# A change to a kernel

A Trainium2 kernel in raw Bass. Each change is traced through the code before it is run; then its result is given, and at the end why.

## The inputs

From the reference program:

~~~python
kernel_name = 'mk_gnn_preln_d2_gnn_r8_59d5f4'
~~~

The reference program's inputs, by name, type and shape:

~~~text
x: float32 [1250, 512]
src: int32 [21250]
dst: int32 [21250]
edge_type_4: int32 [21250]
L0_gnn_wc: float32 [512, 512]
L0_gnn_wn: float32 [512, 512]
L0_gnn_bias: float32 [512]
L1_gnn_self_W: float32 [512, 512]
L1_gnn_self_b: float32 [512]
L1_gnn_rel_W: float32 [4, 512, 512]
L1_gnn_rel_b: float32 [4, 512]
L1_gnn_ln1_w: float32 [512]
L1_gnn_ln1_b: float32 [512]
L1_gnn_W1: float32 [512, 1024]
L1_gnn_b1: float32 [1024]
L1_gnn_W2: float32 [1024, 512]
L1_gnn_b2: float32 [512]
L1_gnn_ln2_w: float32 [512]
L1_gnn_ln2_b: float32 [512]
~~~

## The kernel

This version passes the check below. Parts that the changes do not touch are left out, as marked.

~~~python
import concourse.bass as bass
from concourse import mybir
from contextlib import ExitStack
def build_gnn(nc, x, src, dst, etype, wc, wn, bias0, self_w, self_b, rel_w, rel_b, ln1_w, ln1_b, w1, b1, w2, b2,
              ln2_w, ln2_b, out):
    fp32, fp16, i32 = mybir.dt.float32, mybir.dt.float16, mybir.dt.int32
    ALU, ACT, AX = mybir.AluOpType, mybir.ActivationFunctionType, mybir.AxisListType
    N, D = x.shape
    E = src.shape[0]
    R = rel_w.shape[0]
    F = w1.shape[1]
    P = 128
    EPS = 1e-5
    BR = 125
    NB = N // BR
    KD, KF = D // P, F // P
    EP = 125
    EC = E // EP
# ... lines 19 to 23 left out
    PAIR = 2 * P
    NP = (E + NB * (PAIR - 1)) // PAIR
    T = 2 * NP
    DONE = [NP * (j + 1) // NB for j in range(NB)]
    assert T % 8 == 0 and T % 4 == 0
    RING = 10
    BATCH = 8
    WIDE = 96
    assert NP <= WIDE and 4 * WIDE <= 512
    SORTS = -(-EC // BATCH)
    ONEHOTS = T // BATCH
    REP = 8
# ... lines 36 to 43 left out
    EARLY = 2
    ALPHA_IN = [b - EARLY for b in range(NB)]
# ... lines 46 to 49 left out
    RANK_B = [1, 2, 3, 4, 6, 7, 9, 11, 12]
    KEYS_B = [86, 88]
# ... lines 52 to 58 left out
    LISTS_C = NP + 1
# ... lines 60 to 84 left out
    W2_ORDER = [j for s in range(NP + 40) for j, f in w2_at(s) if f == KF - 1]
    W1_ORDER = [u for s in range(NP + 40) for u in w1_at(s)]
    W1_AT = {u: n for n, u in enumerate(W1_ORDER)}
    W2_AT = {j: n for n, j in enumerate(W2_ORDER)}
    assert W2_ORDER == list(range(NB))
    SPLIT_C = [2, 6, 10, 14]
    NORM_AT = {("h1", j): j for j in range(NB)}
    for s in range(NP + 40):
        for j in slots_at(s, -1):
# ... lines 94 to 103 stand in the diff
        TRU["x1", j] = len(TRU)
    MMU_A, MMU_B, MMU_S, MMU_C = NB, 2 * NB, 2 * NB + NB * R, 2 * NB + NB * (R + 1)
    AHEAD = 3
    SELF_IN = [j - AHEAD for j in range(NB)]
    beta_table = nc.dram_tensor("beta_table", [N, 2 * D], fp16, kind="Internal").ap()
    message_table = nc.dram_tensor("message_table", [N, R * 2 * D], fp16, kind="Internal").ap()
    tables = [beta_table, message_table.rearrange("n (r d) -> (n r) d", r=R)]
    ctx = ExitStack()
    with ctx:
        def sb(name, shape, dt=fp32):
            return ctx.enter_context(nc.sbuf_tensor(name, shape, dt))
        def ps(name, shape, dt=fp32):
            return ctx.enter_context(nc.psum_tensor(name, shape, dt))
        def sem(name):
            return ctx.enter_context(nc.semaphore(name))
        def words(shape, dt):
# ... lines 120 to 122 left out
            return -(-(n * (2 if dt == fp16 else 4)) // 32) * 8
        def zone(name, *uses):
            got, most = [], 0
            for use in uses:
                with ExitStack() as stack:
                    got += [stack.enter_context(nc.sbuf_tensor(n, s, d)) for n, s, d in use]
                most = max(most, sum(words(s, d) for _, s, d in use))
            sb(name, [P, most])
            return got
        CW = D + 2
# ... lines 133 to 139 stand in the diff
        ACC = [ACC0, ACC1]
        def h1T(j, part):
            return ACC0[:, j, :].bitcast(fp16)[:, part * KD * BR:(part + 1) * KD * BR]
        REL_W, wn_raw, wc_raw, WN_P, p2_rep, W1_P, W2_P = zone(
            "zone_weights", [("REL_W", [P, R, 2, KD, D], fp16)],
            [("wn_raw", [P, KD, D], fp32), ("wc_raw", [P, KD, D], fp32), ("WN_P", [P, 2, KD, D], fp16),
             ("p2_rep", [EP, EC, REP], fp16)],
            [("W1_P", [P, 2, KD, F], fp16), ("W2_P", [P, 2, KF, D], fp16)])
        SELF_W, beta_out, bias_raw, xq = zone("zone_self", [("SELF_W", [P, 2, KD, D], fp16)],
                                    [("beta_out", [P, 3, 2 * D], fp16), ("bias_raw", [R + 2, D], fp32)], [("xq", [P, 4, D], fp32)])
        raws = [sb("raw", [P, KD * D]), raw1, raw2]
        h0T, msg_out, GP, gl = zone("zone_h0T", [("h0T", [P, 2, NB, KD * BR], fp16)],
                                    [("msg_out", [P, 2, R, 2 * D], fp16)],
                                    [("GP", [P, 2, 2, KF, 2 * BR], fp16), ("gl", [P, 4, 2 * BR], fp32)])
        WC_P, h1, xT = zone("zone_h1", [("WC_P", [P, 2, KD, D], fp16)],
                                 [("h1", [P, 2, D], fp32)],
# ... lines 156 to 177 stand in the diff
        ln1_sb = sb("ln1_sb", [P, 2, KD])
        junk = sb("junk", [P, KF])
        b1_sum = sb("b1_sum", [P, 1])
        ident = sb("ident", [P, P])
        iota16 = sb("iota16", [P, PAIR], fp16)
        iota_f = sb("iota_f", [P, P])
        index_p = sb("index_p", [P, 1])
        zeros16 = sb("zeros16", [P, 4 * WIDE], fp16)
        ones16 = sb("ones16", [P, P], fp16)
        upper16 = sb("upper16", [P, P], fp16)
        twos = sb("twos", [P, P])
        sel_at = sb("sel_at", [P, 2])
        last = sb("last", [EP, NB + 1], fp16)
        counts16 = sb("counts16", [EP, NB], fp16)
        total_i = sb("total_i", [P, NB], i32)
# ... lines 193 to 199 stand in the diff
        tp = sb("tp", [P, NT])
        bsq = sb("bsq", [R + 2, 1])
        t_f = sb("t_f", [P, NT])
        t_q = sb("t_q", [P, NT], i32)
        s_e = sb("s_e", [P, 2, NT], i32)
        s_i = sb("s_i", [P, 2, NT], i32)
# ... lines 206 to 218 left out
        perm_ps = ps("perm_ps", [P, 512])
        mm = [ps(f"mm{n}", [P, 512]) for n in range(2)]
        tr = ps("tr", [P, 512])
        edges_in = sem("edges_in")
        x_in = [sem(f"x_in{c}") for c in range(2)]
        wn_in, wc_in, bias_in, small_in, ln_in = (sem(n) for n in ("wn_in", "wc_in", "bias_in", "small_in", "ln_in"))
# ... lines 225 to 231 stand in the diff
        sums_made, scales_made = sem("sums_made"), sem("scales_made")
        mean0, var0, pow0, rstd0 = (sem(n) for n in ("mean0", "var0", "pow0", "rstd0"))
        var_ready, rstd_made = sem("var_ready"), sem("rstd_made")
        sums0 = sem("sums0")
# ... lines 236 to 242 left out
        lists_ready, perm_free = sem("lists_ready"), sem("perm_free")
# ... lines 244 to 267 left out
        def _(sp):
            for n, e in enumerate((src, dst, etype)):
                for lo, hi in ((0, 112), (112, EP)):
                    sp.dma_start(edges[lo:hi, n, :], e[lo * EC:hi * EC].rearrange("(p j) -> p j", j=EC)
# ... lines 272 to 307 left out
            for j in range(NB):
                sp.wait_ge(keys_made, 1)
# ... lines 310 to 318 left out
                if j == NB - 2:
                    sp.wait_ge(sorted_, 2)
                    for v, to in ((ln1_w, LN1W), (ln1_b, LN1B), (ln2_w, LN2W), (b2, B2), (ln2_b, LN2B)):
                        sp.dma_start(to[:, :], v.partition_broadcast(P)).then_inc(ln_in, 16)
# ... lines 323 to 325 left out
            for j in range(NB):
                sp.wait_ge(keys_made, 2)
                at = sp.value_load(ids[0:1, 1, j:j + 1], min_val=0, max_val=NB - 1)
                sp.wait_ge(y_ready, j + 1)
                for lo, hi in SPLITS:
                    sp.dma_start(outb[lo:hi, bass.ds(at, 1), :], ob[lo:hi, j % 2, :].unsqueeze(1)
# ... lines 332 to 335 left out
        def _(pool):
# ... lines 337 to 340 left out
                nc.gpsimd.tensor_tensor(rstd[0:BR, s:s + 1], var[0:BR, s:s + 1], minus_half[0:BR, 0:1], ALU.pow
                                        ).then_inc(rstd_made, 1)
            nc.gpsimd.iota(iota_f[:, :], [[1, P]], base=0, channel_multiplier=0, allow_small_or_imprecise_dtypes=True)
            nc.gpsimd.iota(index_p[:, :], [[0, 1]], base=0, channel_multiplier=1, allow_small_or_imprecise_dtypes=True
# ... lines 345 to 350 stand in the diff
            nc.gpsimd.memset(tp[:, :], 0.0).then_inc(consts, 1)
            for c, (a, b) in enumerate(XCUT):
                pool.wait_ge(var0, c + 1)
                nc.gpsimd.tensor_tensor(lnsum[0:BR, 3, a:b], lnsum[0:BR, 2, a:b], minus_half[0:BR, 0:b - a], ALU.pow
                                        ).then_inc(pow0, 1)
            pool.wait_ge(placed, 1)
            for b in range(NB):
                nc.gpsimd.memset(ACC0[0:BR, b, :], 0.0).then_inc(acc_clear, 1)
            for l in range(2):
                pool.wait_ge(lists_ready, l + 1)
# ... lines 361 to 366 left out
                def gather(t):
                    n = l * T + t
# ... lines 369 to 375 left out
                for i in range(NP + (TAIL, 40)[l]):
                    for t in range(2 * (i + LEAD), min(2 * (i + LEAD) + 2, T)):
# ... lines 378 to 384 left out
        def _(act):
            steps = [0]
            def done(ins):
                ins.then_inc(act_step, 1)
                steps[0] += 1
                act.wait_ge(act_step, steps[0])
            def square_sum(of, to):
                return nc.scalar.activation(of, of, ACT.Square, accum_out=to)
            def seg_scales(l, n):
# ... lines 394 to 396 left out
                for c in range(min(BY_ACT[l][n], EC - n * BATCH)):
                    col = n * BATCH + c
                    ins = nc.scalar.activation(paid[0:EP, n % 2, c, 1, :], tileh[0:EP, c, :], ACT.Copy,
                                               scale=pay2[:, l, col:col + 1])
                ins.then_inc(paid_2, 1)
            def reps(l):
                act.wait_ge(reps_wanted, l + 1)
                nc.scalar.copy(p1_rep[:, :, :], p116[:, :].unsqueeze(2).to_broadcast([EP, EC, REP])
# ... lines 405 to 446 left out
            def raw_sum(n, to):
                q = RAWS[n]
                act.wait_ge(raw_in[q], 16 * (RAW_USE[n] + 1))
                square_sum(raws[q][:, :], to).then_inc(raw_free[q], 1)
            for n in range(SORTS):
# ... lines 452 to 471 left out
                if n == SUMS_A[R]:
                    act.wait_ge(raw_free[0], R + 1)
                    act.sem_inc(sums_made, 1)
                if n == SCALE_B + 4:
                    act.wait_ge(scales_made, 2)
                    nc.scalar.activation(BIAS[0:R + 2, :], bias_raw[:, :], ACT.Copy, scale=K[0:R + 2, K_BIAS:K_BIAS + 1]
# ... lines 478 to 483 stand in the diff
                nc.scalar.activation(h1T(j, 0), tr[:, 0:KD * BR], ACT.Copy, scale=HS).then_inc(hT_high, 1)
            for i in range(NP + TAIL):
                if i in SPLIT_B:
                    q = SPLIT_B.index(i)
# ... lines 488 to 493 left out
                            act.wait_ge(beta_stored[s], 32 * len(range(s, NB, 3)))
                    act.wait_ge(raw_in[RAWS[n]], 16 * (RAW_USE[n] + 1))
                    to = REL_W[:, q, 0] if q < R else SELF_W[:, 0]
                    nc.scalar.activation(to, raws[RAWS[n]][:, :].rearrange("p (k n) -> p k n", k=KD), ACT.Copy,
# ... lines 498 to 503 stand in the diff
                    if n == 13:
                        act.wait_ge(raw_free[0], RAW_USE[n] + 1)
                        act.sem_inc(sums_made, 1)
                if i == 22:
                    act.wait_ge(raw_free[1], 1)
                    act.wait_ge(raw_free[2], 1)
                if 22 <= i < 22 + NB:
                    nc.scalar.activation(ACC1[0:BR, i - 22, :], zeros16[0:BR, 0:1].to_broadcast([BR, CW]), ACT.Copy
                                         ).then_inc(acc_clear, 1)
                for j in slots_at(i, LAG):
                    act.wait_ge(rstd_made, j + 1)
                    if j >= 2:
                        act.wait_ge(tr_ready, TRU["h1", j - 2] + 1)
# ... lines 517 to 533 left out
            def self_sum(j):
# ... lines 535 to 539 left out
                act.sem_inc(mm_free, 1)
            for j in range(AHEAD):
                self_sum(j)
            for i in range(NP + 40):
# ... lines 544 to 546 left out
                if i in SPLIT_C:
# ... lines 548 to 554 left out
                    if q < 2:
                        to, k = W1_P[:, 0, 2 * h:2 * h + 2], W1C
                        ins = nc.scalar.activation(to, raw[:, :].rearrange("p (k n) -> p k n", k=2), ACT.Copy,
                                                   scale=S[:, k:k + 1])
                    else:
                        to, k = W2_P[:, 0, 4 * h:4 * h + 4], W2C
                        ins = nc.scalar.activation(to, raw[:, :].rearrange("p (k n) -> p k n", k=4), ACT.Copy,
                                                   scale=S[:, k:k + 1])
                    ins.then_inc(w_high, 1)
                for j in slots_at(i, TRANS + 1):
                    g, a = GROUP_OF[j]
                    act.wait_ge(tr_ready, TRU["x1", j] + 1)
                    if g >= 2 and a == 0:
                        act.wait_ge(mm_ready, MMU_C + W1_AT[g - 2, KF - 1] + 1)
                    nc.scalar.activation(xT[:, g % 2, 0, :, a * BR:(a + 1) * BR],
                                         tr[:, 0:KD * BR].rearrange("p (k n) -> p k n", k=KD), ACT.Copy,
# ... lines 571 to 585 left out
        def _(dve):
            steps = [0]
            def mark(ins):
                ins.then_inc(dve_step, 1)
                steps[0] += 1
                return steps[0]
            def settle():
                dve.wait_ge(dve_step, steps[0])
            def done(ins):
                mark(ins)
                settle()
            V = nc.vector
            def rank_blocks(l):
                seg, other = edges[:, l, :], edges[:, 1 - l, :]
                mark(V.tensor_scalar(ia[:, :], seg, MAGIC, None, ALU.mult))
                V.tensor_scalar(p116[:, :], other, 1.0, None, ALU.add).then_inc(reps_wanted, 1)
                settle()
                done(V.tensor_scalar(ib[:, :], ia[:, :], SHIFT, None, ALU.logical_shift_right))
                done(V.tensor_copy(blk16[:, :], ib[:, :]))
                mark(V.scalar_tensor_tensor(out=segf[:, :], in0=blk16[:, :], scalar=float(-BR), in1=seg, op0=ALU.mult,
                                            op1=ALU.add))
            def rank_masks(l):
                settle()
                for k in range(NB):
                    mark(V.tensor_scalar(mask[l][:, k, :], blk16[:, :], float(k), None, ALU.is_equal))
                if l == 0:
                    done(V.tensor_scalar(pay2[:, l, :], segf[:, :], 1.0, None, ALU.add))
                    mark(V.tensor_copy(p2_rep[:, :, :], pay2[:, l, :].unsqueeze(2).to_broadcast([EP, EC, REP])))
                else:
                    done(V.scalar_tensor_tensor(out=pay2[:, l, :], in0=edges[:, 2, :], scalar=float(1 << TYPE_AT),
                                                in1=segf[:, :], op0=ALU.mult, op1=ALU.add))
                    mark(V.tensor_scalar(pay2[:, l, :], pay2[:, l, :], 1.0, None, ALU.add))
                settle()
            def rank_scan(l):
                done(V.tensor_tensor_scan(seen[l][:, :, :].rearrange("p k j -> p (k j)"),
                                          ones16[0:EP, 0:1].to_broadcast([EP, NB * EC]),
                                          mask[l][:, :, :].rearrange("p k j -> p (k j)"), 0.0, ALU.mult, ALU.add))
                done(V.tensor_copy(last[:, 1:NB + 1], seen[l][:, :, EC - 1]))
                V.tensor_tensor(counts16[:, :], last[:, 1:NB + 1], last[:, 0:NB], ALU.subtract).then_inc(counts_made, 1)
            def rank_order(l):
                dve.wait_ge(tr_ready, TRU[f"rank{l}"] + 1)
                below, total = tr[0:EP, 0:NB], tr[:, NB:2 * NB]
                n, v, at = npairs[:, l, :], order[:, l, :], start[:, l, :]
                done(V.tensor_scalar(total_i[:, :], total, float(PAIR - 1), None, ALU.add))
                done(V.tensor_scalar(total_i[:, :], total_i[:, :], 8, None, ALU.logical_shift_right))
                done(V.tensor_copy(n, total_i[:, :]))
                done(V.scalar_tensor_tensor(out=v, in0=n, scalar=16.0, in1=iota_f[:, 0:NB], op0=ALU.mult, op1=ALU.add))
                others = [P, NB, NB]
                done(V.tensor_tensor(less[:, :, :], v.unsqueeze(1).to_broadcast(others),
                                     v.unsqueeze(2).to_broadcast(others), ALU.is_lt))
                done(V.tensor_tensor(lessn[:, :, :], less[:, :, :], n.unsqueeze(1).to_broadcast(others), ALU.mult))
                done(V.tensor_reduce(at, lessn[:, :, :], AX.X, ALU.add))
                done(V.scalar_tensor_tensor(out=place_at[0:EP, l, :], in0=at[0:EP], scalar=float(PAIR), in1=below,
                                            op0=ALU.mult, op1=ALU.add))
                V.sem_inc(tr_free, 1)
                done(V.scalar_tensor_tensor(out=place_at[0:EP, l, :], in0=place_at[0:EP, l, :], scalar=-1.0,
                                            in1=last[:, 0:NB], op0=ALU.add, op1=ALU.subtract))
            def rank_places(l, ks):
                for k in ks:
                    mark(V.scalar_tensor_tensor(out=place[l][:, k, :], in0=seen[l][:, k, :],
                                                scalar=place_at[0:EP, l, k:k + 1], in1=mask[l][:, k, :], op0=ALU.add,
                                                op1=ALU.mult))
            def rank_sum(l):
                settle()
                p = place[l]
                done(V.tensor_tensor(p[:, 0:5, :], p[:, 0:5, :], p[:, 5:10, :], ALU.add))
                done(V.tensor_tensor(p[:, 5:7, :], p[:, 0:2, :], p[:, 2:4, :], ALU.add))
                done(V.tensor_tensor(p[:, 7, :], p[:, 5, :], p[:, 6, :], ALU.add))
                done(V.tensor_tensor(ia[:, :], p[:, 7, :], p[:, 4, :], ALU.add))
                if l == 0:
                    V.sem_inc(placed, 1)
# ... lines 657 to 672 stand in the diff
                done(V.tensor_tensor(lessn[0:1, :, :], less[0:1, :, :],
                                     iota_f[0:1, 0:NB].unsqueeze(1).to_broadcast([1, NB, NB]), ALU.mult))
                done(V.tensor_reduce(ids_f[:, l, :], lessn[0:1, :, :], AX.X, ALU.add))
                done(V.tensor_copy(ids[:, l, :], ids_f[:, l, :]))
                if l:
                    done(V.tensor_tensor(lessn[0:1, :, :], less[0:1, :, :],
                                         slot[0:1, 0, :].unsqueeze(1).to_broadcast([1, NB, NB]), ALU.mult))
                    done(V.tensor_reduce(ids_f[:, 2, :], lessn[0:1, :, :], AX.X, ALU.add))
                    done(V.tensor_copy(ids[:, 2, :], ids_f[:, 2, :]))
                V.sem_inc(keys_made, 1)
            def sort_onehots(l, n):
                cols = min(BATCH, EC - n * BATCH)
                c = slice(n * BATCH, n * BATCH + cols)
                b = n % 2
                def wide(rep, width):
                    return rep[:, c, :].unsqueeze(2).to_broadcast([EP, cols, width // REP, REP])
                def numbers(width):
                    return iota16[0:EP, 0:width].rearrange("p (a r) -> p a r", r=REP).unsqueeze(1).to_broadcast(
                        [EP, cols, width // REP, REP])
                def made(t):
                    return t.rearrange("p c (a r) -> p c a r", r=REP)
                if n >= 2:
# ... lines 695 to 700 stand in the diff
                    dve.wait_ge(paid_1, l * SORTS + n)
                    if ACT_PAID[l * SORTS + n]:
                        dve.wait_ge(paid_2, ACT_PAID[l * SORTS + n])
                V.tensor_tensor(tiles, numbers(WIDE), wide(tile_rep, WIDE), ALU.is_equal).then_inc(tile_made, 1)
                dve.wait_ge(tile_made, l * SORTS + n + 1)
                a = BY_ACT[l][n]
                if cols > a:
                    V.tensor_tensor(made(paid[0:EP, b, a:cols, 1, :]), tiles[:, a:], wide(p2_rep, WIDE)[:, a:], ALU.mult)
                V.tensor_tensor(made(paid[0:EP, b, 0:cols, 0, :]), tiles, wide(p1_rep, WIDE), ALU.mult
                                ).then_inc(paid_1, 1)
            def sorted_lists():
                by_pair = perm_ps[:, 0:4 * WIDE].rearrange("p (f h w) -> p h w f", f=2, h=2)
                return by_pair[:, 0, 0:NP, :], by_pair[:, 1, 0:NP, :]
            def pairs_of(tiles):
                return tiles.rearrange("p (w f) -> p w f", f=2)
            def lists(l):
                dve.wait_ge(sorted_, l + 1)
                p1, p2 = sorted_lists()
                if l == 0:
                    done(V.tensor_scalar(pairs_of(gidx[:, 0, :]), p1, -1.0, 0.0, ALU.add, ALU.max))
                    V.sem_inc(lists_ready, 1)
                else:
                    done(V.tensor_scalar(pairs_of(pay_i[:, 2, :]), p1, -1.0, 0.0, ALU.add, ALU.max))
                    mark(V.tensor_scalar(pay_i[:, 2, :], pay_i[:, 2, :], R, None, ALU.mult))
                    done(V.tensor_copy(pairs_of(pay_i[:, 0, :]), p2))
                    mark(V.tensor_scalar(pay_i[:, 1, :], pay_i[:, 0, :], TYPE_AT, None, ALU.logical_shift_right))
                    done(V.tensor_scalar(pay_i[:, 0, :], pay_i[:, 0, :], 2 ** TYPE_AT - 1, None, ALU.bitwise_and))
# ... lines 728 to 743 stand in the diff
            key_regs = [dve.alloc_register(f"key{u}") for u in range(4)]
            keys = [None] * 4
            def add_pair(l, i):
                if i % 4 == 0:
                    dve.load(key_regs, key_row[0:1, l, i:i + 4])
                    keys[:] = [dve.snap(r, min_val=0, max_val=NB - 1) for r in key_regs]
                n = l * NP + i
                dve.wait_ge(tile_done, 2 * (n + 1))
                dve.wait_ge(added, n)
                a = ACC[l][0:BR, bass.ds(keys[i % 4], 1), 0:D + 1]
                V.tensor_tensor(a, a, pair[n % 2][0:BR, 0:D + 1].unsqueeze(1), ALU.add).then_inc(added, 1)
# ... lines 755 to 758 left out
            def moments(of, s):
                done(V.bn_stats(stats[0:BR, s, :], of))
                done(V.bn_aggr(mv[0:BR, s, :], stats[0:BR, s, :]))
                mark(V.tensor_scalar(negmu[0:BR, s:s + 1], mv[0:BR, s, 0:1], -1.0, None, ALU.mult))
                V.tensor_scalar(var[0:BR, s:s + 1], mv[0:BR, s, 1:2], EPS, None, ALU.add).then_inc(var_ready, 1)
            def scales(a, b, name):
                dve.wait_ge(tr_ready, TRU[name] + 1)
                w = slice(a, b)
                done(V.tensor_copy(t_f[:, w], tr[:, 32:32 + b - a]))
                V.sem_inc(tr_free, 1)
# ... lines 769 to 771 left out
                done(V.tensor_scalar(t_q[:, w], t_f[:, w].bitcast(i32), 24, None, ALU.logical_shift_right))
                mark(V.tensor_scalar(s_e[:, 0, w], t_q[:, w], -1, 205, ALU.mult, ALU.add))
# ... lines 774 to 780 left out
            V.sem_inc(cleared, 1)
            dve.wait_ge(consts, 2)
            mark(V.tensor_scalar(upper16[:, :], iota_f[:, :], index_p[:, 0:1], None, ALU.is_gt))
            mark(V.tensor_scalar(ident[:, :], iota_f[:, :], index_p[:, 0:1], None, ALU.is_equal))
            done(V.tensor_scalar(sel_at[:, 0:1], index_p[:, :], 32.0, -32.0, ALU.is_ge, ALU.mult))
            done(V.tensor_tensor(sel_at[:, 1:2], sel_at[:, 0:1], index_p[:, :], ALU.add))
            done(V.tensor_scalar(SEL[:, :, :], iota16[:, 0:R + 2].unsqueeze(2).to_broadcast([P, R + 2, BR]),
                                 sel_at[:, 1:2], HS, ALU.is_equal, ALU.mult))
            V.sem_inc(cleared, 1)
# ... lines 790 to 794 left out
            scales(WN, WC, "scale_a")
            done(V.tensor_scalar(const(K_WN), RS[:, WN:WN + 1], 32.0, None, ALU.mult))
            V.sem_inc(scales_made, 1)
# ... lines 798 to 815 left out
            rank_tiles(0)
# ... lines 817 to 826 left out
            def weight_low(n, of, to, high, k):
                dve.wait_ge(w_high, n)
                return V.scalar_tensor_tensor(out=to, in0=of, scalar=S[0:to.shape[0], k:k + 1], in1=high, op0=ALU.mult,
                                              op1=ALU.subtract)
            for n in range(SORTS):
# ... lines 832 to 845 left out
                if n == SCALE_B:
                    dve.wait_ge(sums_made, 2)
                    done(V.tensor_scalar(tp[:, SELF:SELF + 1], tp[:, SELF:SELF + 1], float(KD + 1), None, ALU.add))
                    V.scalar_tensor_tensor(out=tp[0:R + 2, WC:W1C], in0=ident[0:R + 2, 0:R + 2], scalar=bsq[:, :],
                                           in1=tp[0:R + 2, WC:W1C], op0=ALU.mult, op1=ALU.add).then_inc(sums_made, 1)
                if n == SCALE_B + 3:
                    scales(WC, W1C, "scale_b")
                    mark(V.tensor_scalar(const(K_WC), RS[:, WC:WC + 1], 1.0 / HS, None, ALU.mult))
                    done(V.tensor_reduce(const(K_MIN), S[:, REL:SELF], AX.X, ALU.min))
                    mark(V.tensor_scalar(const(K_SELF), RS[:, SELF:SELF + 1], 1.0 / HS, None, ALU.mult))
                    mark(V.tensor_scalar(K[:, K_REL:K_REL + R], RS[:, REL:SELF], const(K_MIN), TO_TABLE, ALU.mult,
                                         ALU.mult))
                    done(V.reciprocal(const(K_MSG), const(K_MIN)))
                    mark(V.tensor_scalar(const(K_MSG), const(K_MSG), 32.0, None, ALU.mult))
                    done(V.tensor_tensor(sq6[:, :], S[0:R + 2, WC:W1C], ident[0:R + 2, 0:R + 2], ALU.mult))
                    done(V.tensor_reduce(K[0:R + 2, K_BIAS:K_BIAS + 1], sq6[:, :], AX.X, ALU.add))
                    V.sem_inc(scales_made, 1)
            def add_alpha(b):
                u = MMU_A + b
                dve.wait_ge(mm_ready, u + 1)
# ... lines 866 to 880 stand in the diff
            for i in range(NP + TAIL):
                if i % 4 == 0 and 4 <= i < NP - 4:
                    onehots(0, i // 4 + 1)
                for b in range(EARLY, NB):
                    if ALPHA_IN[b] + 1 == i:
                        add_alpha(b)
                if i < NP:
                    add_pair(0, i)
                for j in slots_at(i, -1):
# ... lines 890 to 897 left out
                    done(V.scalar_tensor_tensor(out=a.unsqueeze(1), in0=a.unsqueeze(1), scalar=inv[0:BR, j:j + 1],
# ... lines 899 to 902 left out
                    V.tensor_copy(XA[0:BR, at, :], a.unsqueeze(1)).then_inc(x_kept, 1)
                for q in range(R + 1):
                    if SPLIT_B[q] + 1 == i:
                        to = REL_W[:, q] if q < R else SELF_W[:, :]
                        n = 5 + q
                        weight_low(4 + q, raws[RAWS[n]][:, :].rearrange("p (k n) -> p k n", k=KD), to[:, 1],
                                   to[:, 0], REL + q).then_inc(w_low, 1)
                        dve.wait_ge(w_low, 4 + q)
                        V.sem_inc(raw_free[RAWS[n]], 1)
                if i == SELF_PLUS:
                    dve.wait_ge(raw_in[RAWS[5 + R]], 16 * (RAW_USE[5 + R] + 1))
                    for k in range(KD):
                        d = raws[RAWS[5 + R]][:, k * D + k * P:k * D + (k + 1) * P]
                        ins = V.tensor_tensor(d, d, ident[:, :], ALU.add)
                        if k == KD - 1:
                            ins.then_inc(self_plus, 1)
                        else:
                            mark(ins)
                if i == RANK_B[0]:
                    rank_blocks(1)
                if i == RANK_B[1]:
                    rank_masks(1)
                if i == RANK_B[2]:
                    rank_scan(1)
                if i == RANK_B[4]:
                    rank_order(1)
                if i == RANK_B[5]:
                    rank_places(1, range(5))
                if i == RANK_B[6]:
                    rank_places(1, range(5, NB))
                if i == RANK_B[7]:
# ... lines 934 to 945 stand in the diff
                    settle()
                    V.tensor_tensor(tp[:, W1C:W1C + 1], tp[:, W1C:W1C + 1], b1_sum[:, :], ALU.add).then_inc(sums_made, 1)
                if i == SCALE_C:
                    scales(W1C, NT, "scale_c")
                    mark(V.tensor_scalar(const(K_X), S[:, LNW:LNW + 1], 2.0 ** -5, None, ALU.mult))
                    done(V.tensor_tensor(const(K_PRE), RS[:, LNW:LNW + 1], RS[:, W1C:W1C + 1], ALU.mult))
                    mark(V.tensor_scalar(const(K_PRE), const(K_PRE), 2.0 ** 5, None, ALU.mult))
# ... lines 953 to 956 left out
                    V.sem_inc(scales_made, 1)
                for j in slots_at(i, TRANS + 1):
                    dve.wait_ge(hT_high, j + 1)
                    V.scalar_tensor_tensor(out=h1T(j, 1), in0=tr[:, 0:KD * BR], scalar=HS, in1=h1T(j, 0), op0=ALU.mult,
                                           op1=ALU.subtract).then_inc(hT_low, 1)
                    dve.wait_ge(hT_low, j + 1)
                    V.sem_inc(tr_free, 1)
                if i == LISTS_C:
                    lists(1)
                    seg_reps(1)
# ... lines 967 to 969 left out
                for j, m in units_at(i):
# ... lines 971 to 977 left out
                    V.sem_inc(mm_free, 1)
# ... lines 979 to 982 left out
            def second_norm(j):
                dve.wait_ge(w2_ready, j + 1)
                done(V.scalar_tensor_tensor(out=xq[0:BR, j % 4, :], in0=perm_ps[0:BR, :],
                                            scalar=K[0:BR, K_OUT:K_OUT + 1], in1=xq[0:BR, j % 4, :], op0=ALU.mult,
                                            op1=ALU.add))
                V.sem_inc(w2_free, 1)
                v = xq[0:BR, j % 4, :]
                moments(v, 2 + j % 2)
                mark(V.scalar_tensor_tensor(out=v, in0=v, scalar=mv[0:BR, 2 + j % 2, 0:1], in1=LN2W[0:BR, :],
                                            op0=ALU.subtract, op1=ALU.mult))
            def output(j):
# ... lines 994 to 999 left out
                done(V.scalar_tensor_tensor(out=v, in0=v, scalar=rstd[0:BR, 2 + j % 2:3 + j % 2], in1=LN2B[0:BR, :],
                                            op0=ALU.mult, op1=ALU.add))
                V.tensor_tensor(ob[0:BR, j % 2, :].unsqueeze(1), v.unsqueeze(1), XA[0:BR, at, :], ALU.add
                                ).then_inc(y_ready, 1)
            for i in range(NP + 40):
                if i % 4 == 0 and 4 <= i < NP - 4:
# ... lines 1006 to 1013 left out
                if i < NP:
                    add_pair(1, i)
                for j in slots_at(i, -1):
                    dve.wait_ge(added, NP + DONE[j])
# ... lines 1018 to 1025 left out
                    done(V.scalar_tensor_tensor(out=v.unsqueeze(1), in0=ACC1[0:BR, j, 0:D].unsqueeze(1),
# ... lines 1027 to 1029 left out
                    mark(V.scalar_tensor_tensor(out=v, in0=v, scalar=mv[0:BR, j % 2, 0:1], in1=LN1W[0:BR, :],
                                                op0=ALU.subtract, op1=ALU.mult))
                for j in slots_at(i, LAG):
# ... lines 1033 to 1035 left out
                    V.scalar_tensor_tensor(out=v, in0=v, scalar=rstd[0:BR, j % 2:j % 2 + 1], in1=LN1B[0:BR, :],
                                           op0=ALU.mult, op1=ALU.add).then_inc(x1_made, 1)
                for q in range(4):
                    if SPLIT_C[q] + 1 == i:
                        n = 14 + q
                        h = q % 2
                        k, of, col = ((2, W1_P, W1C), (4, W2_P, W2C))[q // 2]
                        weight_low(9 + q, raws[0][:, :].rearrange("p (k n) -> p k n", k=k),
                                   of[:, 1, k * h:k * h + k], of[:, 0, k * h:k * h + k], col).then_inc(w_low, 1)
                        dve.wait_ge(w_low, 9 + q)
                        V.sem_inc(raw_free[0], 1)
                for j in slots_at(i, TRANS + 1):
                    g, a = GROUP_OF[j]
                    dve.wait_ge(xT_high, j + 1)
                    V.scalar_tensor_tensor(out=xT[:, g % 2, 1, :, a * BR:(a + 1) * BR],
                                           in0=tr[:, 0:KD * BR].rearrange("p (k n) -> p k n", k=KD),
# ... lines 1052 to 1054 left out
                    V.sem_inc(tr_free, 1)
                    done(V.tensor_tensor(xq[0:BR, j % 4, :], xq[0:BR, j % 4, :], B2[0:BR, :], ALU.add))
# ... lines 1057 to 1061 left out
        def _(pe):
            def mul(*a, **k):
                return nc.tensor.matmul(*a, **k)
            def tr_bank(name):
                pe.wait_ge(tr_free, TRU[name])
                return tr
# ... lines 1068 to 1071 left out
            def rank_totals(l):
                pe.wait_ge(counts_made, l + 1)
                bank = tr_bank(f"rank{l}")
                mul(bank[0:EP, 0:NB], upper16[0:EP, 0:EP], counts16[:, :], start=True, stop=True)
                mul(bank[:, NB:2 * NB], ones16[0:EP, :], counts16[:, :], start=True, stop=True).then_inc(tr_ready, 1)
            def scale_sums(a, b, name, made):
# ... lines 1078 to 1083 stand in the diff
                pe.wait_ge(paid_1, l * SORTS + n + 1)
                if ACT_PAID[l * SORTS + n + 1]:
                    pe.wait_ge(paid_2, ACT_PAID[l * SORTS + n + 1])
                if n == 0:
                    if l:
                        pe.wait_ge(perm_free, l)
                    whole_bank(True)
                for c in range(min(BATCH, EC - n * BATCH)):
                    col = n * BATCH + c
                    for half in range(2):
                        ins = mul(perm_ps[:, half * 2 * WIDE:(half + 1) * 2 * WIDE],
                                  plain[0:EP, n % 2, c, half * P:(half + 1) * P],
                                  paid[0:EP, n % 2, c, :, :].rearrange("p h t -> p (h t)"), start=False, stop=False)
# ... lines 1097 to 1099 left out
            def three_terms(bank, left, right, ks, first, last_):
                for k in ks:
                    high, low = left(0, k), left(1, k)
                    ins = mul(bank, high, right(0, k), start=(first and k == ks[0]), stop=False)
                    mul(bank, high, right(1, k), start=False, stop=False)
                    ins = mul(bank, low, right(0, k), start=False, stop=(last_ and k == ks[-1]))
# ... lines 1106 to 1112 left out
            scale_sums(WN, WC, "scale_a", 1)
            for n in range(SORTS):
                sort_columns(0, n)
                for b in range(NB):
                    if TR_IN[b] == n:
# ... lines 1118 to 1120 left out
                        for k in range(KD):
                            ins = nc.tensor.transpose(pair[b % 2][:, k * BR:(k + 1) * BR],
                                                      H0[0:BR, b, k * P:(k + 1) * P], ident[0:BR, 0:BR])
# ... lines 1124 to 1131 left out
                if n == SCALE_B + 1:
                    scale_sums(WC, W1C, "scale_b", 3)
            pe.wait_ge(beta_low, NB)
            pe.wait_ge(h0T_low, NB)
            pe.sem_inc(mm_free, NB)
            def gather_pair(l, i):
                n = l * NP + i
# ... lines 1139 to 1141 left out
                bank = pair[n % 2][0:BR, :]
                for half in range(2):
# ... lines 1144 to 1146 left out
                    mul(bank[:, 0:D], ones_of, rows[:, t % RING, 0:D], start=(half == 0), stop=False)
                    mul(bank[:, 0:D], ones_of, rows[:, t % RING, D:2 * D], start=False, stop=(half == 1))
                    mul(bank[:, D:D + 1], ones_of, ones16[:, 0:1], start=(half == 0), stop=(half == 1)
                        ).then_inc(tile_done, 1)
            def alpha(b):
                pe.wait_ge(w_low, 2)
                u = MMU_A + b
                bank = mm_bank(u)[0:BR, :]
                three_terms(bank, of_h0(b), lambda part, k: WC_P[:, part, k, :], range(KD), True, False)
# ... lines 1156 to 1162 stand in the diff
                    gather_pair(0, i)
                for b in range(NB):
                    if ALPHA_IN[b] == i:
                        alpha(b)
                if i == RANK_B[3]:
# ... lines 1168 to 1173 stand in the diff
                    for k in range(KD):
                        ins = nc.tensor.transpose(bank[:, k * BR:(k + 1) * BR], h1[0:BR, j % 2, k * P:(k + 1) * P],
                                                  ident[0:BR, 0:BR])
                    ins.then_inc(tr_ready, 1)
                for j, h in halves_at(i):
# ... lines 1179 to 1182 left out
                    if part == 0:
                        bank = mm_bank(u)
                        if j == 0:
                            pe.wait_ge(w_low, 4 + m)
                    bank = mm[u % 2][0:BR, :]
                    right = lambda part_, k, m=m: REL_W[:, m, part_, k, :]
                    three_terms(bank, of_h1(j), right, [0, 1] if part == 0 else [2, 3], part == 0, False)
                    if part == 1:
                        mul(bank, SEL[:, m + 1, :], BIAS[:, :], start=False, stop=True).then_inc(mm_ready, 1)
                if i - 3 in SORT_OF:
                    sort_columns(1, SORT_OF[i - 3])
            def self_unit(j):
# ... lines 1195 to 1197 left out
                bank = mm_bank(u)[0:BR, :]
                three_terms(bank, of_h1(j), lambda part, k: SELF_W[:, part, k, :], range(KD), True, False)
                mul(bank, SEL[:, R + 1, :], BIAS[:, :], start=False, stop=True).then_inc(mm_ready, 1)
            for j in range(AHEAD):
                self_unit(j)
            for i in range(NP + 40):
                if i < NP:
# ... lines 1205 to 1208 left out
                for j in slots_at(i, TRANS):
                    pe.wait_ge(x1_made, j + 1)
                    bank = tr_bank(("x1", j))
                    for k in range(KD):
                        ins = nc.tensor.transpose(bank[:, k * BR:(k + 1) * BR], xq[0:BR, j % 4, k * P:(k + 1) * P],
                                                  ident[0:BR, 0:BR])
                    ins.then_inc(tr_ready, 1)
                for g, f in w1_at(i):
# ... lines 1217 to 1222 left out
                    bank = mm_bank(u)[:, 0:nodes]
                    for k in range(KD):
                        high, low = (W1_P[:, part, k, f * P:(f + 1) * P] for part in range(2))
                        xh, xl = (xT[:, g % 2, part, k, 0:nodes] for part in range(2))
                        mul(bank, high, xh, start=(k == 0), stop=False)
                        mul(bank, high, xl, start=False, stop=False)
                        ins = mul(bank, low, xh, start=False, stop=(k == KD - 1))
                    ins.then_inc(mm_ready, 1)
                for j, f in w2_at(i):
                    g, a = GROUP_OF[j]
                    if f == 0:
                        if j:
                            pe.wait_ge(w2_free, j)
                        else:
                            pe.wait_ge(perm_free, 2)
# ... lines 1238 to 1241 left out
                    bank = perm_ps[0:BR, :]
                    mul(bank, high, W2_P[:, 0, f, :], start=(f == 0), stop=False)
                    mul(bank, high, W2_P[:, 1, f, :], start=False, stop=False)
# ... lines 1245 to 1266 left out
~~~

## The check

Each version is built for the chip and then run in the instruction-level simulator with its race detector on. The run must end, and the outputs must be finite and agree with the reference within bounds. A version can fail by a data race, a semaphore race, a deadlock, NaN or inf, wrong values, a read of memory that it has not written, or a refusal by the build. The simulator fills memory that was never written with NaN and refuses most reads of bytes that still belong to an earlier tile.

## Change 1, to the kernel above

~~~diff
--- before.py
+++ after.py
@@ -94,10 +94,12 @@
             NORM_AT["x1", j] = len(NORM_AT)
         for j in out_at(s):
             NORM_AT["y", j] = len(NORM_AT)
-    TRU = {"rank0": 0, "scale_a": 1, "scale_b": 2, "rank1": 3}
+    TRU = {"rank0": 0, "scale_a": 1, "scale_b": 2, ("keys", 0): 3, "rank1": 4}
     for s in range(NP + TAIL):
         if s == SCALE_C:
             TRU["scale_c"] = len(TRU)
+        if s == KEYS_B[0] + 1:
+            TRU["keys", 1] = len(TRU)
         for j in slots_at(s, TRANS):
             TRU["h1", j] = len(TRU)
     for j in range(NB):
@@ -133,7 +135,7 @@
         XA = sb("XA", [P, NB, D])
         def rank_scratch(l):
             return [(f"mask{l}", [EP, NB, EC], fp16), (f"seen{l}", [EP, NB, EC], fp16),
-                    (f"place{l}", [EP, NB, EC], fp32), ("reach0", [1, NP, NB], fp16)]
+                    (f"place{l}", [EP, NB, EC], fp32)]
         ACC0, mask0, seen0, place0 = zone("zone_acc0", [("ACC0", [P, NB, CW], fp32)], rank_scratch(0)[:3])
         ACC1, H0, raw1, raw2 = zone("zone_acc1", [("ACC1", [P, NB, CW], fp32)], [("H0", [P, NB, D], fp32)],
                                     [("raw1", [P, KD * D], fp32), ("raw2", [P, KD * D], fp32)])
@@ -156,22 +158,21 @@
                                  [("xT", [P, 2, 2, KD, 2 * BR], fp16)])
         rows = sb("rows", [P, RING, 2 * D], fp16)
         onehot = sb("onehot", [P, 2, BATCH, P], fp16)
-        plain, tileh, paid, LN1W, LN1B, LN2W, B2, LN2B, ob, mask1, seen1, place1, reach0 = zone(
+        plain, tileh, paid, LN1W, LN1B, LN2W, B2, LN2B, ob, mask1, seen1, place1 = zone(
             "zone_sort", [("plain", [P, 2, BATCH, PAIR], fp16), ("tileh", [P, BATCH, WIDE], fp16),
                           ("paid", [P, 2, BATCH, 2, WIDE], fp16)],
             [("LN1W", [P, D], fp32), ("LN1B", [P, D], fp32), ("LN2W", [P, D], fp32), ("B2", [P, D], fp32),
              ("LN2B", [P, D], fp32), ("ob", [P, 2, D], fp32)], rank_scratch(1))
         row_rep, tile_rep, p1_rep = (sb(n, [EP, EC, REP], fp16) for n in ("row_rep", "tile_rep", "p1_rep"))
-        edges, pay_i, reach1 = zone("zone_edges", [("edges", [EP, 3, EC], i32)], [("pay_i", [P, 3, T], i32)],
-                                    [("reach1", [1, NP, NB], fp16)])
+        edges, pay_i = zone("zone_edges", [("edges", [EP, 3, EC], i32)], [("pay_i", [P, 3, T], i32)])
+        reach = sb("reach", [P, NB])
         ia, ib = (sb(n, [EP, EC], i32) for n in ("ia", "ib"))
         segf = sb("segf", [EP, EC])
         pay2 = sb("pay2", [EP, 2, EC])
         blk16, p116 = (sb(n, [EP, EC], fp16) for n in ("blk16", "p116"))
         gidx = sb("gidx", [P, 2, T], i32)
         seg_rep = sb("seg_rep", [P, T, REP], fp16)
-        mask, seen, place, reach = ([a, b] for a, b in (
-            (mask0, mask1), (seen0, seen1), (place0, place1), (reach0, reach1)))
+        mask, seen, place = ([a, b] for a, b in ((mask0, mask1), (seen0, seen1), (place0, place1)))
         BIAS = sb("BIAS", [P, D], fp16)
         SEL = sb("SEL", [P, R + 2, BR], fp16)
         b1_sb = sb("b1_sb", [P, KF])
@@ -193,7 +194,8 @@
         npairs, order, slot, start, place_at, ends = (sb(n, [P, 2, NB]) for n in (
             "npairs", "order", "slot", "start", "place_at", "ends"))
         less, lessn = (sb(n, [P, NB, NB], d) for n, d in (("less", fp16), ("lessn", fp32)))
-        key_f = sb("key_f", [1, NP])
+        key_f = sb("key_f", [NP, 1])
+        iota_1 = sb("iota_1", [P, P], fp16)
         key_row = sb("key_row", [1, 2, NP], i32)
         ids_f = sb("ids_f", [1, 4, NB])
         ids = sb("ids", [1, 4, NB], i32)
@@ -225,7 +227,8 @@
         raw_in, raw_free = ([sem(f"{n}{q}") for q in range(3)] for n in ("raw_in", "raw_free"))
         consts, cleared = sem("consts"), sem("cleared")
         dve_step, act_step = sem("dve_step"), sem("act_step")
-        keys_made, placed = sem("keys_made"), sem("placed")
+        keys_made, placed, keys_found = sem("keys_made"), sem("placed"), sem("keys_found")
+        seg_reps_made, rows_found, rows_copied = sem("seg_reps_made"), sem("rows_found"), sem("rows_copied")
         counts_made = sem("counts_made")
         tr_ready, tr_free = sem("tr_ready"), sem("tr_free")
         mm_ready, mm_free = sem("mm_ready"), sem("mm_free")
@@ -345,6 +348,7 @@
                            ).then_inc(consts, 1)
             nc.gpsimd.iota(iota16[:, :], [[1, PAIR]], base=0, channel_multiplier=0,
                            allow_small_or_imprecise_dtypes=True)
+            nc.gpsimd.iota(iota_1[:, :], [[1, P]], base=1, channel_multiplier=0, allow_small_or_imprecise_dtypes=True)
             nc.gpsimd.memset(ones16[:, :], 1.0)
             nc.gpsimd.memset(twos[:, :], 2.0)
             nc.gpsimd.memset(minus_half[:, :], -0.5)
@@ -478,6 +482,10 @@
                                          ).then_inc(w_high, 1)
                     nc.scalar.activation(WC_P[:, 0], wc_raw[:, :, :], ACT.Copy, scale=S[:, WC:WC + 1]
                                          ).then_inc(w_high, 1)
+            act.wait_ge(lists_ready, 1)
+            nc.scalar.copy(seg_rep[:, :, :].rearrange("p (w f) r -> p w f r", f=2),
+                           perm_ps[:, 0:4 * WIDE].rearrange("p (f h w) -> p h w f", f=2, h=2)[:, 1, 0:NP, :]
+                           .unsqueeze(3).to_broadcast([P, NP, 2, REP])).then_inc(seg_reps_made, 1)
             def transposed(j):
                 act.wait_ge(tr_ready, TRU["h1", j] + 1)
                 act.wait_ge(x_kept, j + 1)
@@ -498,6 +506,11 @@
                                          scale=S[:, REL + q:REL + q + 1]).then_inc(w_high, 1)
                 if i == RANK_B[0] + 2:
                     reps(1)
+                if i == RANK_B[8] + 1:
+                    act.wait_ge(rows_found, 1)
+                    for to, of in ((row_rep, ia), (tile_rep, ib)):
+                        nc.scalar.copy(to[:, :, :], of[:, :].unsqueeze(2).to_broadcast([EP, EC, REP])
+                                       ).then_inc(rows_copied, 1)
                 if i in SUMS_C:
                     n = 10 + SUMS_C.index(i)
                     raw_sum(n, lnsum[:, n - 10, 0:1])
@@ -657,16 +670,21 @@
             def rank_rows(l):
                 mark(V.tensor_scalar(ib[:, :], ia[:, :], 8, None, ALU.logical_shift_right))
                 done(V.tensor_scalar(ia[:, :], ia[:, :], PAIR - 1, None, ALU.bitwise_and))
-                mark(V.tensor_copy(row_rep[:, :, :], ia[:, :].unsqueeze(2).to_broadcast([EP, EC, REP])))
+                if l:
+                    V.sem_inc(rows_found, 1)
+                else:
+                    mark(V.tensor_copy(row_rep[:, :, :], ia[:, :].unsqueeze(2).to_broadcast([EP, EC, REP])))
             def rank_tiles(l):
                 done(V.tensor_copy(tile_rep[:, :, :], ib[:, :].unsqueeze(2).to_broadcast([EP, EC, REP])))
             def rank_keys(l):
                 done(V.tensor_reduce(slot[:, l, :], less[:, :, :], AX.X, ALU.add))
                 done(V.tensor_tensor(ends[:, l, :], start[:, l, :], npairs[:, l, :], ALU.add))
-                done(V.tensor_tensor(reach[l][:, :, :], ends[0:1, l, :].unsqueeze(1).to_broadcast([1, NP, NB]),
-                                     iota_f[0:1, 0:NP].unsqueeze(2).to_broadcast([1, NP, NB]), ALU.is_le))
-                done(V.tensor_reduce(key_f[:, :], reach[l][:, :, :], AX.X, ALU.add))
-                done(V.tensor_scalar(key_row[:, l, :], key_f[:, :], float(NB - 1), None, ALU.min))
+                done(V.tensor_scalar(reach[:, :], ends[:, l, :], index_p[:, 0:1], None, ALU.is_le))
+                V.tensor_reduce(key_f[:, :], reach[0:NP, :], AX.X, ALU.add).then_inc(keys_found, 1)
+            def key_rows(l):
+                dve.wait_ge(tr_ready, TRU["keys", l] + 1)
+                done(V.tensor_scalar(key_row[:, l, :], tr[0:1, 0:NP], float(NB - 1), None, ALU.min))
+                V.sem_inc(tr_free, 1)
             def rank_ids(l):
                 done(V.tensor_tensor(less[0:1, :, :], slot[0:1, l, :].unsqueeze(1).to_broadcast([1, NB, NB]),
                                      iota_f[0:1, 0:NB].unsqueeze(2).to_broadcast([1, NB, NB]), ALU.is_equal))
@@ -695,6 +713,7 @@
                     dve.wait_ge(sort_used, l * (SORTS - 1) + n - 1)
                 if n == 0:
                     dve.wait_ge(reps_made, l + 1)
+                    dve.wait_ge(rows_copied, 2 * l)
                 tiles = made(tileh[0:EP, 0:cols, :])
                 V.tensor_tensor(made(plain[0:EP, b, 0:cols, :]), numbers(PAIR), wide(row_rep, PAIR), ALU.is_equal)
                 if l * SORTS + n >= 1:
@@ -728,16 +747,16 @@
                     done(V.tensor_tensor(gidx[:, 1, :], pay_i[:, 2, :], pay_i[:, 1, :], ALU.add))
                     V.sem_inc(lists_ready, 1)
             def seg_reps(l):
-                of = pairs_of(pay_i[:, 0, :]) if l else sorted_lists()[1]
-                done(V.tensor_scalar(seg_rep[:, :, :].rearrange("p (w f) r -> p w f r", f=2),
-                                     of.unsqueeze(3).to_broadcast([P, NP, 2, REP]), -1.0, None, ALU.add))
+                done(V.tensor_copy(seg_rep[:, :, :].rearrange("p (w f) r -> p w f r", f=2),
+                                   pairs_of(pay_i[:, 0, :]).unsqueeze(3).to_broadcast([P, NP, 2, REP])))
+                V.sem_inc(seg_reps_made, 1)
                 V.sem_inc(perm_free, 1)
             def onehots(l, q):
                 n = l * ONEHOTS + q
                 if n >= 2:
                     dve.wait_ge(tile_done, BATCH * (n - 1))
                 V.tensor_tensor(onehot[:, n % 2].rearrange("p c (a r) -> p c a r", r=REP),
-                                iota16[:, 0:P].rearrange("p (a r) -> p a r", r=REP).unsqueeze(1).to_broadcast(
+                                iota_1[:, :].rearrange("p (a r) -> p a r", r=REP).unsqueeze(1).to_broadcast(
                                     [P, BATCH, P // REP, REP]),
                                 seg_rep[:, q * BATCH:(q + 1) * BATCH, :].unsqueeze(2).to_broadcast(
                                     [P, BATCH, P // REP, REP]), ALU.is_equal).then_inc(onehot_made, 1)
@@ -866,15 +885,16 @@
                 V.scalar_tensor_tensor(out=XA[0:BR, b, :], in0=mm[u % 2][0:BR, :], scalar=K[0:BR, K_WC:K_WC + 1],
                                        in1=XA[0:BR, b, :], op0=ALU.mult, op1=ALU.add).then_inc(mm_free, 1)
             weight_low(3, wc_raw[:, :, :], WC_P[:, 1], WC_P[:, 0], WC).then_inc(w_low, 1)
+            rank_keys(0)
             lists(0)
             V.scalar_tensor_tensor(out=BIAS[32:32 + R + 2, :], in0=bias_raw[:, :],
                                    scalar=K[0:R + 2, K_BIAS:K_BIAS + 1], in1=BIAS[0:R + 2, :], op0=ALU.mult,
                                    op1=ALU.subtract).then_inc(w_low, 1)
-            seg_reps(0)
+            rank_ids(0)
+            dve.wait_ge(seg_reps_made, 1)
             onehots(0, 0)
+            key_rows(0)
             add_alpha(0)
-            rank_keys(0)
-            rank_ids(0)
             add_alpha(1)
             onehots(0, 1)
             dve.wait_ge(acc_clear, NB)
@@ -934,12 +954,12 @@
                     rank_sum(1)
                 if i == RANK_B[8]:
                     rank_rows(1)
-                if i == RANK_B[8] + 2:
-                    rank_tiles(1)
                 if i == KEYS_B[0]:
                     rank_keys(1)
                 if i == KEYS_B[1]:
                     rank_ids(1)
+                if i == KEYS_B[0] + 2:
+                    key_rows(1)
                 if i == SCALE_C - 1:
                     dve.wait_ge(sums_made, 4)
                     mark(V.tensor_tensor(tp[:, W1C:W2C + 1], lnsum[:, 0:4:2, 0], lnsum[:, 1:4:2, 0], ALU.add))
@@ -1078,6 +1098,10 @@
                 pe.wait_ge(sums_made, made)
                 bank = tr_bank(name)
                 mul(bank[:, 32:32 + b - a], twos[:, :], tp[:, a:b], start=True, stop=True).then_inc(tr_ready, 1)
+            def keys_across(l):
+                pe.wait_ge(keys_found, l + 1)
+                bank = tr_bank(("keys", l))
+                mul(bank[0:1, 0:NP], key_f[:, :], ident[0:NP, 0:NP], start=True, stop=True).then_inc(tr_ready, 1)
             def whole_bank(first):
                 return mul(perm_ps[:, 0:4 * WIDE], zeros16[:, 0:P], zeros16[:, :], start=first, stop=not first)
             def sort_columns(l, n):
@@ -1156,7 +1180,9 @@
                 if b == 0:
                     pe.wait_ge(w_low, 3)
                 mul(bank, SEL[:, 0, :], BIAS[:, :], start=False, stop=True).then_inc(mm_ready, 1)
-            for b in range(EARLY):
+            alpha(0)
+            keys_across(0)
+            for b in range(1, EARLY):
                 alpha(b)
             for i in range(NP + TAIL):
                 if i < NP:
@@ -1168,6 +1194,8 @@
                     rank_totals(1)
                 if i == SCALE_C:
                     scale_sums(W1C, NT, "scale_c", 5)
+                if i == KEYS_B[0] + 1:
+                    keys_across(1)
                 for j in slots_at(i, TRANS):
                     pe.wait_ge(h1_made, j + 1)
                     bank = tr_bank(("h1", j))
~~~

### Trace

1. Hunks in order.
- `TRU`: new uses `("keys", 0)` at 3, `rank1` moved to 4, and `("keys", 1)` added at step `KEYS_B[0] + 1` = 87. This is the `tr` bank numbering.
- `rank_scratch` and the zones lose `reach0` and `reach1`; a new `reach` [P, NB] fp32 is added.
- `key_f` goes from [1, NP] to [NP, 1]; `iota_1` [P, P] fp16 is new.
- Semaphores `keys_found`, `seg_reps_made`, `rows_found` and `rows_copied` are new.
- Pool: an `iota` into `iota_1`, base 1.
- ACT: a copy from `perm_ps` into `seg_rep` after `lists_ready` 1; copies into `row_rep` and `tile_rep` at step `RANK_B[8] + 1` = 13.
- DVE: `rank_rows`, `rank_keys`, new `key_rows`; `sort_onehots` waits for `rows_copied`; `seg_reps` drops its `l == 0` source and the -1; `onehots` compares with `iota_1`.
- DVE prologue: `rank_keys(0)` and `rank_ids(0)` move earlier, `seg_reps(0)` becomes a wait on `seg_reps_made`, and `key_rows(0)` is added. In the loop `rank_tiles(1)` goes and `key_rows(1)` comes.
- PE: `keys_across(l)`, a matmul into `tr[0:1, 0:NP]`, after `alpha(0)` and at step 87.

2. Does the `tr` numbering match PE's issue order? PE issues rank0, scale_a, scale_b, then `keys_across(0)` (number 3), then `rank_totals(1)` at step `RANK_B[3]` = 4 of the loop (number 4). In a step PE issues `scale_c`, then keys, then the h1 transposes, and the `TRU` loop appends in that same order. `keys_across(0)` waits for `tr_free` ≥ 3, which the three earlier DVE users give, and `key_rows` gives the fourth. This closes on `TRU = {"rank0": 0, "scale_a": 1, "scale_b": 2, ("keys", 0): 3, "rank1": 4}`.

3. Is the new key arithmetic the same? `start` and `npairs` are written on all P partitions (`total = tr[:, NB:2 * NB]`, `others = [P, NB, NB]`), so `ends` is valid on every partition. `reach[p, b]` is `ends[b] <= index_p[p]`; its row sum is the key of pair p. The matmul has `key_f` [NP, 1] as stationary and `ident[0:NP, 0:NP]` as moving, so its output is [1, NP] fp32 with at most 96 columns, within one bank. The operands are in SBUF and the result is in PSUM, where VectorE may read it. The values are small integers and pass the identity unchanged. `ident` was written by DVE and settled by the following `done` long before `keys_found`. The numbers close.

4. Can `reach` or `key_f` be overwritten by `rank_keys(1)` while still read? The reduce increments `keys_found`, PE waits for it, PE's matmul increments `tr_ready`, and `key_rows(0)` waits for that count. `rank_keys(1)` comes after `key_rows(0)` on DVE, so both old reads are finished. This closes on `dve.wait_ge(tr_ready, TRU["keys", l] + 1)`.

5. Can the prologue block? DVE order: `weight_low(3, ...)`, `rank_keys(0)`, `lists(0)`, the BIAS instruction, `rank_ids(0)`, the wait for `seg_reps_made` 1, `onehots(0, 0)`, `key_rows(0)`, `add_alpha(0)`. PE's `alpha(0)` wants `w_low` 2 and 3; the third comes from the BIAS instruction, ahead of the waits on PE in `key_rows(0)` and `add_alpha(0)`. Then `keys_across(0)` has `keys_found` 1. ACT's copy needs `lists_ready` 1, given in `lists(0)`. The prologue therefore does not block on these.

6. Is `seg_rep` equivalent? Before, list value minus 1 was compared with 0..127; now the value is compared with 1..128. `pay2[:, 0]` is `segf + 1`, so an empty slot is 0 and matches nothing. For list 1, `pay_i[:, 0, :]` holds the masked value with the +1 still in it. `iota_1` is written by Pool before the `memset` of `tp` that carries the last `consts` increment, and DVE waits `consts` 2. ACT reads PSUM and writes SBUF fp16, which is legal. After `lists(0)` settles, DVE does not touch `perm_ps` until `lists(1)`, so ACT's read meets no other engine there unless PE writes. What stops PE is the next question.

7. What orders PE's second sort after ACT's read of `perm_ps`? PE does
`if l: pe.wait_ge(perm_free, l)` followed by `whole_bank(True)`. With l = 1 it wants `perm_free` ≥ 1. In the old code the increment was `V.sem_inc(perm_free, 1)` at the end of `seg_reps(l)`, called as `seg_reps(0)` in the prologue and `seg_reps(1)` at `LISTS_C`. That gave 1 and then 2; the second is wanted by `pe.wait_ge(perm_free, 2)` before the first W2 matmul. The old totals match exactly.

8. Who gives the first increment now? The call `seg_reps(0)` is deleted. ACT's replacement ends with `.then_inc(seg_reps_made, 1)`, a different semaphore. DVE follows with `dve.wait_ge(seg_reps_made, 1)` and then `onehots(0, 0)`; neither raises `perm_free`. `lists(0)` raises `lists_ready` and, through `done`, `dve_step`, but not `perm_free`. The one printed increment left is inside `seg_reps(1)`. Some lines are left out, but they are unchanged, and an extra hidden increment would have made the old PE waits of 1 and 2 pass before the bank was free. So `perm_free` is 0 when PE meets the first `sort_columns(1, 0)`.

9. Can `seg_reps(1)` supply it? DVE reaches it at step `LISTS_C` = NP + 1, after `lists(1)`, whose first line is `dve.wait_ge(sorted_, l + 1)`, that is `sorted_` ≥ 2. The second `sorted_` count belongs to the second sort, which PE performs through `sort_columns(1, SORT_OF[i - 3])`. PE stands at that sort's first column waiting for `perm_free` 1. So PE waits for DVE's `seg_reps(1)`, and DVE's `seg_reps(1)` waits for PE's second sort. PE's queue runs in order, so its later `gather_pair(0, i)` does not run either, and DVE will stop even earlier, in `add_pair(0, i)` at `dve.wait_ge(tile_done, 2 * (n + 1))`. No engine can move on: this is a cycle on every schedule.

10. The remaining places. `rank_rows(1)` settles `ib` with the `done` after it, then raises `rows_found`; ACT writes `row_rep` and `tile_rep`, each with one `rows_copied` increment, and `sort_onehots(1, 0)` waits for `2 * l` = 2. For l = 0 that wait is 0. The counts agree. At step 88 DVE does `rank_ids(1)` and then `key_rows(1)`; PE's `keys_across(1)` at step 87 has `keys_found` 2 from step 86, so this would close if PE got there. Space: `reach` and `iota_1` add about 300 bytes a partition, and `key_f` shrinking to one column gives back a similar amount, so no shortage arises.

11. Weighing. Bank numbering, key arithmetic, `seg_rep` offset and the row copies all close. The moved copy took over the data of `seg_reps(0)` but not its release of `perm_ps`. The missing first `perm_free` is certain to stop PE at the first column of the second sort, and no printed access goes wrong before that point. The forecast is a hang with PE waiting on `perm_free`.

Verdict before the run: it deadlocks (chance of passing: 3 in 100).

### Result

The version deadlocked.

~~~text
DeadlockException: Deadlock detected!
simulate(): machine quiescent with 49 timeline(s) still parked — deadlock:
  core 0 I-1121: parked on SemWait { wait: SyncWait { sync_type: semaphore, id: 170, ant_name: Some("tile_done"), wait_mode: sem_ge_imm, wait_value: Some(41), wait_reg: None }, receive_overhead_ns: 8 }
  core 0 I-12357: parked on SemWait { wait: SyncWait { sync_type: semaphore, id: 178, ant_name: Some("msg_low"), wait_mode: sem_ge_imm, wait_value: Some(2), wait_reg: None }, receive_overhead_ns: 0 }
  core 0 I-2706: parked on SemWait { wait: SyncWait { sync_type: semaphore, id: 127, ant_name: Some("mm_ready"), wait_mode: sem_ge_imm, wait_value: Some(23), wait_reg: None }, receive_overhead_ns: 8 }
  core 0 I-4220: parked on SemWait { wait: SyncWait { sync_type: semaphore, id: 170, ant_name: Some("tile_done"), wait_mode: sem_ge_imm, wait_value: Some(42), wait_reg: None }, receive_overhead_ns: 11 }
[cut]
~~~

## Trying a fix

Steps 8 and 9 found this fault: the first `perm_free` increment is missing. The `tile_done` 42 wait is `add_pair(0, 20)`, since 2 * (20 + 1) = 42, starved by the stopped PE. The 41 is likely a ring wait; PE's own `perm_free` wait is likely in the cut part.

~~~diff
--- before.py
+++ after.py
@@ -893,4 +893,5 @@
             rank_ids(0)
             dve.wait_ge(seg_reps_made, 1)
+            V.sem_inc(perm_free, 1)
             onehots(0, 0)
             key_rows(0)
~~~

DVE raises `perm_free` after its own settled reads in `lists(0)` and after ACT's read, counted by `seg_reps_made`. PE's `whole_bank(True)` is thus ordered behind both readers, and `seg_reps(1)` still brings the total to 2 for the first W2 matmul. No wait or memory is added. The remaining risk is a second fault in the key or row copies of list 1, which the hang may have hidden; their printed counts close. Chance of passing: 88 in 100.

The patched version passed the check.

The pass confirms that the missing `perm_free` increment caused the hang, and that the key and row copies of list 1 hold up in the simulator; the patched version was not run on a chip. The patch cures the fault and keeps the whole change. It gives up nothing beyond the needed order, since DVE already waited there. ACT could release the bank instead, once `seg_reps_made` shows its copy finished. The `tile_done` 41 reading is a guess at left-out lines, and the printed part of the message shows no wait on `perm_free`.

## Why change 1 failed

The deciding rule comes from the code: each count that a `perm_free` wait needs must be reached by an increment, raised once all readers of the bank have finished. Before the change the call `seg_reps(0)` both read `perm_ps` on DVE and, after its `done`, released the bank, so read and release could not part. By the code a chip would hang too: the semaphore wait cannot be met. A chip was not run.

The trace in hindsight. Steps 7 to 9 decided it, and they hold but for one sentence of step 8, which is false as a general claim: "an extra hidden increment would have made the old PE waits of 1 and 2 pass before the bank was free" applies only to one that comes early, and it reasons about left-out lines. Step 9's early stop of DVE in `add_pair(0, i)` agrees with the message. The patched version passed with the release as its only edit, which supports the missing first increment.

To carry over. When a read of a shared PSUM bank moves to another engine and its old helper call is deleted, list every semaphore that the helper raised and check that each count its waiters need is still raised, by the new reader or by an engine that has waited for it, after the read completes.
